# A change to a kernel

A Trainium2 kernel in Tile. Each change is traced through the code before it is run; then its result is given, and at the end why.

## The inputs

The reference program's inputs, by name, type and shape:

~~~text
L0_attn_hidden_states: float32 [1, 2048, 1024]
L0_attn_wq: float32 [1024, 1024]
L0_attn_bq: float32 [1024]
L0_attn_wk: float32 [1024, 1024]
L0_attn_bk: float32 [1024]
L0_attn_wv: float32 [1024, 1024]
L0_attn_bv: float32 [1024]
L0_attn_wl: float32 [1024, 1024]
L0_attn_bl: float32 [1024]
L0_ffn_w1: float32 [2752, 1024]
L0_ffn_w2: float32 [2752, 1024]
L0_ffn_w3: float32 [1024, 2752]
~~~

## The kernel

This version passes the check below.

~~~python
import math
from contextlib import ExitStack
import numpy as np
import concourse.bass as bass
import concourse.tile as tile
from concourse import mybir
from concourse.bass import ts
from concourse.masks import make_identity
from concourse._compat import with_exitstack
FP = mybir.dt.float32
AF = mybir.ActivationFunctionType
ALU = mybir.AluOpType
AX = mybir.AxisListType
PSUM = bass.MemoryType.PSUM
P = 128
S = 2048
E = 1024
NH = 32
D = 32
F = 2752
EPS = 1e-5
BLOCK = 64
KC = E // P
NT = S // P
NFULL = F // P
HALF = F - NFULL * P
TB = 512
NTB = S // TB
GROUPS = [list(range(g, min(g + 4, NFULL + 1))) for g in range(0, NFULL + 1, 4)]
BIG = float(2.0**100)
NF4_CODE = np.array(
    [-1.0, -0.6961928009986877, -0.5250730514526367, -0.39491748809814453,
     -0.28444138169288635, -0.18477343022823334, -0.09105003625154495, 0.0,
     0.07958029955625534, 0.16093020141124725, 0.24611230194568634,
     0.33791524171829224, 0.44070982933044434, 0.5626170039176941,
     0.7229568362236023, 1.0],
    dtype=np.float32,
)
NF4_BOUNDS = (NF4_CODE[:-1] + NF4_CODE[1:]) * np.float32(0.5)
NNEG = 7
@with_exitstack
def preln_block_kernel(
    ctx: ExitStack,
    tc: tile.TileContext,
    x: bass.AP,
    wqT: bass.AP,
    wkT: bass.AP,
    wvT: bass.AP,
    qb: bass.AP,
    kb: bass.AP,
    vb: bass.AP,
    w1: bass.AP,
    w2: bass.AP,
    w3: bass.AP,
    out: bass.AP,
):
    nc = tc.nc
    xf = x.flatten_outer_dims()
    of = out.flatten_outer_dims()
    const = ctx.enter_context(tc.tile_pool(name="const", bufs=1))
    ident = const.tile([P, P], FP, name="ident")
    make_identity(nc, ident)
    eps = const.tile([P, 1], FP, name="eps")
    nc.gpsimd.memset(eps, EPS)
    mhalf = const.tile([P, 1], FP, name="mhalf")
    nc.gpsimd.memset(mhalf, -0.5)
    edge = const.tile([P, 15], FP, name="edge")
    for i, b in enumerate(NF4_BOUNDS):
        e = np.nextafter(b, np.float32(1)) if i < NNEG else b
        nc.gpsimd.memset(edge[:, i : i + 1], -float(e) * BIG)
    x1d = [tc.dram_tile([P, E], FP, name=f"x1d{i}") for i in range(NT)]
    xTd = [tc.dram_tile([P, KC, TB], FP, name=f"xTd{t}") for t in range(NTB)]
    wd = {}
    dqp = ctx.enter_context(tc.tile_pool(name="dq", bufs=2))
    fs = ctx.enter_context(tc.tile_pool(name="fs", bufs=2))
    pools = {}
    def mean_var(pool, src, dst):
        st = pool.tile([P, 2, 6], FP, tag="st", name="st")
        for j in range(2):
            nc.vector.bn_stats(st[:, j, :], src[:, ts(j, 512)])
        nc.vector.bn_aggr(dst, st.rearrange("p a b -> p (a b)"))
    def inv_std(dst, var):
        nc.gpsimd.tensor_tensor(dst, var, eps, ALU.add)
        nc.gpsimd.tensor_tensor(dst, dst, mhalf, ALU.pow)
    jobs = []
    for g in GROUPS:
        for c in g:
            jobs += [("1", c), ("2", c)] if c < NFULL else [("12", c)]
        jobs += [("3", c) for c in g]
    def load_w(kind, c):
        h0, hn = c * P, min(P, F - c * P)
        t = dqp.tile([P, E], FP, tag="wn", name="wn")
        if kind == "3":
            nc.sync.dma_start(
                t[:, : KC * hn].rearrange("p (k h) -> p k h", h=hn),
                w3[:, h0 : h0 + hn].rearrange("(k p) h -> p k h", p=P),
            )
        elif kind == "12":
            nc.sync.dma_start(t[:hn, :], w1[h0 : h0 + hn, :])
            nc.sync.dma_start(t[hn : 2 * hn, :], w2[h0 : h0 + hn, :])
        else:
            nc.sync.dma_start(t, (w1 if kind == "1" else w2)[h0 : h0 + hn, :])
        return t
    def dequant(kind, c, wn):
        hn = min(P, F - c * P)
        n = KC * hn if kind == "3" else E
        nb = n // BLOCK
        v = wn[:, :n]
        v3 = v.rearrange("p (b e) -> p b e", e=BLOCK)
        am = fs.tile([P, 16], FP, tag="am", name="am")[:, :nb]
        rc = fs.tile([P, 16], FP, tag="rc", name="rc")[:, :nb]
        nc.vector.tensor_reduce(am, v3, AX.X, ALU.max, apply_absolute_value=True)
        nc.vector.scalar_tensor_tensor(rc, am, 0.0, am, ALU.is_equal, ALU.add)
        nc.vector.reciprocal(rc, rc)
        nc.vector.tensor_tensor(v3, v3, rc.unsqueeze(2).to_broadcast([P, nb, BLOCK]), ALU.mult)
        yield
        r = dqp.tile([P, E], FP, tag="r", name="r")[:, :n]
        for i in range(15):
            t = dqp.tile([P, E], FP, tag="sg", name="sg", bufs=3)[:, :n]
            nc.scalar.activation(t, v, AF.Identity, bias=edge[:, i : i + 1], scale=BIG)
            code = float(NF4_CODE[i + 1])
            if i == 0:
                nc.vector.tensor_scalar(r, t, code, -1.0, ALU.min, ALU.max)
            else:
                nc.vector.scalar_tensor_tensor(r, t, code, r, ALU.min, ALU.max)
            yield
        r3 = r.rearrange("p (b e) -> p b e", e=BLOCK)
        nc.vector.tensor_tensor(r3, r3, am.unsqueeze(2).to_broadcast([P, nb, BLOCK]), ALU.mult)
        yield
        q = hn if kind == "3" else P
        d = tc.dram_tile([q, KC, P], FP, name=f"wd{kind}_{c}")
        o = dqp.tile([P, KC, P], FP, tag="wo", name="wo")
        for half in range(2):
            pt = pools["psum"](half)
            for k in range(4):
                j = 4 * half + k
                nc.tensor.transpose(pt[:q, k, :], r[:, j * q : (j + 1) * q], ident)
            nc.scalar.copy(o[:q, ts(half, 4), :], pt[:q])
            yield
        nc.scalar.dma_start(d, o[:q])
        wd[kind, c] = d
    def background():
        ahead = load_w(*jobs[0])
        for n, (kind, c) in enumerate(jobs):
            wn = ahead
            if n + 1 < len(jobs):
                ahead = load_w(*jobs[n + 1])
            yield from dequant(kind, c, wn)
    bg = background()
    def advance(n):
        for _ in range(n):
            next(bg, None)
    def until(kind, c):
        while (kind, c) not in wd:
            next(bg)
    with ExitStack() as s1:
        wpool = s1.enter_context(tc.tile_pool(name="wqkv", bufs=1))
        work = s1.enter_context(tc.tile_pool(name="work", bufs=1))
        small = s1.enter_context(tc.tile_pool(name="small", bufs=2))
        ps_pj = s1.enter_context(tc.tile_pool(name="ps_pj", bufs=2, space=PSUM))
        ps_at = s1.enter_context(tc.tile_pool(name="ps_at", bufs=1, space=PSUM))
        def psum_w(half):
            if half == 0:
                pools["pt"] = ps_pj.tile([P, KC, P], FP, tag="pj", name="ptw")
            return pools["pt"][:, ts(half, 4), :]
        pools["psum"] = psum_w
        xt = {}
        def load_x(i):
            xt[i] = work.tile([P, E], FP, tag="x", name="xt", bufs=4)
            nc.sync.dma_start(xt[i], xf[ts(i, P), :])
        for i in range(2):
            load_x(i)
        biases = []
        for nm, b in (("qb", qb), ("kb", kb), ("vb", vb)):
            t = wpool.tile([P, 32], FP, tag=nm, name=nm)
            for g in range(4):
                nc.scalar.dma_start(t[g * 32 : (g + 1) * 32, :], b)
            biases.append(t)
        qb_sb, kb_sb, vb_sb = biases
        ws = []
        for nm, w in (("wq", wqT), ("wk", wkT), ("wv", wvT)):
            t = wpool.tile([P, KC, E], FP, tag=nm, name=nm)
            for k in range(KC):
                nc.sync.dma_start(t[:, k, :], w[ts(k, P), :])
            ws.append(t)
        wq_sb, wk_sb, wv_sb = ws
        def normed(src):
            mv = small.tile([P, 2], FP, tag="mv", name="mv")
            rs = small.tile([P, 1], FP, tag="rs", name="rs")
            mean_var(small, src, mv)
            inv_std(rs, mv[:, 1:2])
            xn = work.tile([P, E], FP, tag="xn", name="xn")
            nc.vector.tensor_scalar(xn, src, mv[:, 0:1], rs, ALU.subtract, ALU.mult)
            return xn
        def transposed(xn, tag, split=False):
            t = work.tile([P, KC, P], FP, tag=tag, name=tag, bufs=2)
            pt = ps_pj.tile([P, KC, P], FP, tag="pj", name="pt")
            for k in range(KC):
                nc.tensor.transpose(pt[:, k, :], xn[:, ts(k, P)], ident)
            nc.scalar.copy(t, pt)
            if not split:
                return t
            tV = work.tile([P, KC, P], FP, tag="xnV", name="xnV")
            nc.scalar.copy(
                tV.rearrange("p k (c m) -> p k c m", c=4),
                pt.rearrange("p k (m c) -> p k c m", c=4),
            )
            return t, tV
        def project(pj, lhsT, w, n):
            for k in range(KC):
                nc.tensor.matmul(
                    pj[:, ts(n, 512)],
                    lhsT[:, k, :],
                    w[:, k, ts(n, 512)],
                    start=(k == 0),
                    stop=(k == KC - 1),
                )
        def new_pj(nm):
            return ps_pj.tile([P, E], FP, tag="pj", name=nm)
        def qk_half(t, pj, n):
            nc.vector.transpose(
                t.rearrange("p s h -> p h s")[:, ts(n, 16), :],
                pj[:, ts(n, 512)].rearrange("p (h d) -> p h d", d=D),
            )
        def add_bias(t, b):
            nc.vector.tensor_tensor(t, t, b.unsqueeze(1).to_broadcast([P, 32, 32]), ALU.add)
        def scores(at, qd, kd, part):
            for s in range(16 * part, 16 * part + 16):
                c, s4 = s % 4, s // 4
                for g in range(4):
                    r = slice(g * 32, (g + 1) * 32)
                    nc.tensor.matmul(
                        at[c * 32 : (c + 1) * 32, g, s4 * 32 : (s4 + 1) * 32],
                        qd[r, s, :],
                        kd[r, s, :],
                        start=True,
                        stop=True,
                    )
        def softmax_T(at):
            sc = at[:, :, 0:256].rearrange("p g (s t) -> p g s t", t=NH)
            mx = small.tile([P, 4, 8], FP, tag="mx", name="mx")
            nc.vector.tensor_reduce(mx, sc, AX.X, ALU.max)
            pr = work.tile([P, 32, NH], FP, tag="pr", name="pr")
            nc.vector.tensor_tensor(
                pr.rearrange("p (g s) t -> p g s t", g=4),
                sc,
                mx.unsqueeze(3).to_broadcast([P, 4, 8, NH]),
                ALU.subtract,
            )
            nc.scalar.activation(pr, pr, AF.Exp, scale=1.0 / math.sqrt(D))
            sm = small.tile([P, 32], FP, tag="sm", name="sm")
            nc.vector.tensor_reduce(sm, pr, AX.X, ALU.add)
            nc.vector.reciprocal(sm, sm)
            nc.vector.tensor_tensor(pr, pr, sm.unsqueeze(2).to_broadcast([P, 32, NH]), ALU.mult)
            prT = work.tile([P, 32, NH], FP, tag="prT", name="prT")
            nc.vector.transpose(prT, pr)
            return prT
        def context(at, prT, vd, part):
            for s4 in range(4 * part, 4 * part + 4):
                for g in range(4):
                    m = 8 * g + s4
                    for c in range(4):
                        r = slice(c * 32, (c + 1) * 32)
                        nc.tensor.matmul(
                            at[g * 32 : (g + 1) * 32, c, s4 * 32 : (s4 + 1) * 32],
                            prT[r, m, :],
                            vd[r, m, :],
                            start=True,
                            stop=True,
                        )
        def residual(i, at):
            cx = work.tile([P, E], FP, tag="cx", name="cx")
            nc.vector.transpose(
                cx.rearrange("p (h d) -> p d h", d=D),
                at[:, :, 0:256].rearrange("p c (s d) -> p d s c", d=D),
            )
            x1 = work.tile([P, E], FP, tag="x1", name="x1", bufs=2)
            nc.vector.tensor_tensor(x1, xt.pop(i), cx, ALU.add)
            nc.sync.dma_start(x1d[i], x1)
            return x1
        def keep_T(i, xn):
            t = transposed(xn, "xT")
            nc.scalar.dma_start(xTd[i // 4][:, :, ts(i % 4, P)], t)
        xnT, xnV = transposed(normed(xt[0]), "xnT", split=True)
        prev = None
        for i in range(NT + 1):
            if i + 2 < NT:
                load_x(i + 2)
            go = i < NT
            if go:
                pq = new_pj("pq")
                project(pq, xnT, wq_sb, 0)
            if prev is not None:
                at = ps_at.tile([P, 4, 512], FP, tag="at", name="sc")
                scores(at, prev[0], prev[1], 0)
            if go:
                project(pq, xnT, wq_sb, 1)
            if prev is not None:
                scores(at, prev[0], prev[1], 1)
            if go:
                qd = work.tile([P, 32, NH], FP, tag="qd", name="qd")
                qk_half(qd, pq, 0)
                qk_half(qd, pq, 1)
                advance(5)
            if prev is not None:
                prT = softmax_T(at)
            if go:
                add_bias(qd, qb_sb)
                pk = new_pj("pk")
                project(pk, xnT, wk_sb, 0)
                advance(2)
                project(pk, xnT, wk_sb, 1)
                kd = work.tile([P, 32, NH], FP, tag="kd", name="kd")
                qk_half(kd, pk, 0)
                qk_half(kd, pk, 1)
                add_bias(kd, kb_sb)
                advance(4)
            if i + 1 < NT:
                xn = normed(xt[i + 1])
            if prev is not None:
                at = ps_at.tile([P, 4, 512], FP, tag="at", name="cx")
                context(at, prT, prev[2], 0)
            if go:
                pv = new_pj("pv")
                project(pv, xnV, wv_sb, 0)
            if prev is not None:
                context(at, prT, prev[2], 1)
                x1 = residual(i - 1, at)
            if go:
                advance(2)
                project(pv, xnV, wv_sb, 1)
                vd = work.tile([P, 32, D], FP, tag="vd", name="vd")
                nc.vector.transpose(
                    vd.rearrange("p m d -> p d m"), pv.rearrange("p (t d) -> p d t", d=D)
                )
                add_bias(vd, vb_sb)
            if i + 1 < NT:
                xnT, xnV = transposed(xn, "xnT", split=True)
            if prev is not None:
                keep_T(i - 1, normed(x1))
            advance(6)
            prev = (qd, kd, vd) if go else None
    big = ctx.enter_context(tc.tile_pool(name="big", bufs=1, reuse_waits="tile"))
    wT = ctx.enter_context(tc.tile_pool(name="wT", bufs=1, reuse_waits="tile"))
    hp = ctx.enter_context(tc.tile_pool(name="hp", bufs=2, reuse_waits="tile"))
    ps_gu = ctx.enter_context(tc.tile_pool(name="ps_gu", bufs=4, space=PSUM, reuse_waits="tile"))
    ps_tr = ctx.enter_context(tc.tile_pool(name="ps_tr", bufs=1, space=PSUM, reuse_waits="tile"))
    ps_po = ctx.enter_context(tc.tile_pool(name="ps_po", bufs=3, space=PSUM, reuse_waits="tile"))
    pools["psum"] = lambda half: ps_tr.tile([P, 4, P], FP, tag="tr", name="ptw")
    xT = []
    for tb in range(NTB):
        t = big.tile([P, KC, TB], FP, tag=f"xT{tb}", name=f"xT{tb}")
        nc.sync.dma_start(t, xTd[tb])
        xT.append(t)
    def load_wT(kind, c):
        until(kind, c)
        d = wd[kind, c]
        if kind == "3":
            t = wT.tile([P, E], FP, tag="w3T", name="w3T", bufs=6)
            src = d.rearrange("p k d -> p (k d)")
            if c == NFULL:
                for half in range(2):
                    nc.sync.dma_start(t[ts(half, HALF), :], src)
            else:
                nc.sync.dma_start(t, src)
        else:
            t = wT.tile([P, KC, P], FP, tag="w12T", name="w12T", bufs=4)
            nc.sync.dma_start(t, d)
        return t
    RATE = 0.72
    owed = 0.0
    def spent(us):
        nonlocal owed
        owed += us * RATE
        n = int(owed)
        owed -= n
        advance(n)
    def gate_up(pp, w, tb):
        for k in range(KC):
            nc.tensor.matmul(pp, w[:, k, :], xT[tb][:, k, :], start=(k == 0), stop=(k == KC - 1))
    def hidden(c, tbp):
        hs = []
        if c < NFULL:
            w1T, w2T = load_wT("1", c), load_wT("2", c)
            for tb in (2 * tbp, 2 * tbp + 1):
                pg = ps_gu.tile([P, TB], FP, tag="gu", name="pg")
                pu = ps_gu.tile([P, TB], FP, tag="gu", name="pu")
                gate_up(pg, w1T, tb)
                gate_up(pu, w2T, tb)
                si = hp.tile([P, TB], FP, tag="si", name="si")
                nc.scalar.activation(si, pg, AF.Silu)
                h = hp.tile([P, TB], FP, tag="h", name="h", bufs=10)
                nc.vector.tensor_tensor(h, si, pu, ALU.mult)
                hs.append(h)
                spent(13.7)
        else:
            w = load_wT("12", c)
            si = hp.tile([P, TB], FP, tag="si", name="si")
            h = hp.tile([P, TB], FP, tag="h", name="h", bufs=10)
            for j in range(2):
                pp = ps_gu.tile([P, TB], FP, tag="gu", name="pgu")
                gate_up(pp, w, 2 * tbp + j)
                r = ts(j, HALF)
                nc.scalar.activation(si[r, :], pp[:HALF, :], AF.Silu)
                nc.vector.tensor_tensor(h[r, :], si[r, :], pp[HALF:, :], ALU.mult)
            hs = [h, h]
        return hs
    def down(g, tbp, hs):
        w3T = {c: load_wT("3", c) for c in g}
        full = [c for c in g if c < NFULL]
        last = g is GROUPS[-1]
        for q in range(4):
            at = []
            for j in range(2):
                i = 8 * tbp + 4 * j + q
                a = hp.tile([P, E], FP, tag="acc", name="acc", bufs=4)
                nc.sync.dma_start(a, x1d[i])
                at.append((i, a))
            for n in range(2):
                pos = []
                for j in range(2):
                    po = ps_po.tile([P, 512], FP, tag="po", name="po")
                    for c in full:
                        nc.tensor.matmul(
                            po,
                            hs[c][j][:, ts(q, P)],
                            w3T[c][:, ts(n, 512)],
                            start=(c == g[0]),
                            stop=(c == g[-1]),
                        )
                    pos.append(po)
                if g[-1] == NFULL:
                    for j in range(2):
                        r = ts(j, HALF)
                        nc.tensor.matmul(
                            pos[j],
                            hs[NFULL][j][r, ts(q, P)],
                            w3T[NFULL][r, ts(n, 512)],
                            start=False,
                            stop=True,
                        )
                for j in range(2):
                    a = at[j][1][:, ts(n, 512)]
                    nc.vector.tensor_tensor(a, a, pos[j], ALU.add)
                spent(1.7 * len(full))
            for i, a in at:
                nc.sync.dma_start(of[ts(i, P), :] if last else x1d[i], a)
    late = None
    for g in GROUPS:
        for tbp in range(2):
            hs = {}
            for c in g:
                hs[c] = hidden(c, tbp)
                if late is not None:
                    down(*late)
                    late = None
            late = (g, tbp, hs)
    down(*late)
_OUTS = [((1, S, E), "float32")]
def kernel(**inputs):
    import numpy as _np
    import concourse.bacc as _bacc
    import concourse.tile as _tile
    from concourse import mybir as _mybir
    from concourse.bass_utils import run_bass_kernel_spmd as _run
    a = {k: _np.asarray(v) for k, v in inputs.items()}
    given = {
        "x": a["L0_attn_hidden_states"],
        "wqT": a["L0_attn_wq"].T,
        "wkT": a["L0_attn_wk"].T,
        "wvT": a["L0_attn_wv"].T,
        "qb": a["L0_attn_bq"].reshape(NH, D).T,
        "kb": a["L0_attn_bk"].reshape(NH, D).T,
        "vb": a["L0_attn_bv"].reshape(NH, D),
        "w1": a["L0_ffn_w1"],
        "w2": a["L0_ffn_w2"],
        "w3": a["L0_ffn_w3"],
    }
    nc = _bacc.Bacc("TRN2", target_bir_lowering=False, num_devices=1)
    arrays, args = {}, []
    for name, v in given.items():
        v = _np.ascontiguousarray(v)
        arrays[f"in_{name}_dram"] = v
        args.append(nc.dram_tensor(f"in_{name}_dram", v.shape, _mybir.dt.from_np(v.dtype), kind="ExternalInput").ap())
    for i, (shape, dtype) in enumerate(_OUTS):
        dt = _mybir.dt.from_np(_np.dtype(dtype))
        args.append(nc.dram_tensor(f"out_{i}_dram", shape, dt, kind="ExternalOutput").ap())
    with _tile.TileContext(nc) as tc:
        preln_block_kernel(tc, *args)
    r = _run(nc, [arrays], core_ids=[0])
    got = tuple(r.results[0][f"out_{i}_dram"] for i in range(len(_OUTS)))
    return got[0]
~~~

## The check

Each version is built for the chip and then run in the instruction-level simulator with its race detector on. The run must end, and the outputs must be finite and agree with the reference within bounds. A version can fail by a data race, a semaphore race, a deadlock, NaN or inf, wrong values, a read of memory that it has not written, or a refusal by the build. The simulator fills memory that was never written with NaN and refuses most reads of bytes that still belong to an earlier tile. Tile gives a tile its slot at its first write; tiles of one tag take their slots in the order in which the code first writes them, while other ready work may be reordered; a deadlock over slots is found when the kernel is built.

## Change 1, to the kernel above

~~~diff
--- before.py
+++ after.py
@@ -25,7 +25,9 @@
 NFULL = F // P
 HALF = F - NFULL * P
 TB = 512
-NTB = S // TB
+NTBP = S // (2 * TB)
+RATE = 0.78
+XOPS = ("B11", "B12", "B21", "B22", "T1", "T2", "T3", "T4")
 GROUPS = [list(range(g, min(g + 4, NFULL + 1))) for g in range(0, NFULL + 1, 4)]
 BIG = float(2.0**100)
 NF4_CODE = np.array(
@@ -69,11 +71,15 @@
         e = np.nextafter(b, np.float32(1)) if i < NNEG else b
         nc.gpsimd.memset(edge[:, i : i + 1], -float(e) * BIG)
     x1d = [tc.dram_tile([P, E], FP, name=f"x1d{i}") for i in range(NT)]
-    xTd = [tc.dram_tile([P, KC, TB], FP, name=f"xTd{t}") for t in range(NTB)]
+    xd = {
+        (op, t): tc.dram_tile([P, 4, TB], FP, name=f"xd{op}_{t}")
+        for op in XOPS
+        for t in range(NTBP)
+    }
     wd = {}
     dqp = ctx.enter_context(tc.tile_pool(name="dq", bufs=2))
     fs = ctx.enter_context(tc.tile_pool(name="fs", bufs=2))
-    pools = {}
+    hook = {}
     def mean_var(pool, src, dst):
         st = pool.tile([P, 2, 6], FP, tag="st", name="st")
         for j in range(2):
@@ -101,72 +107,98 @@
         else:
             nc.sync.dma_start(t, (w1 if kind == "1" else w2)[h0 : h0 + hn, :])
         return t
-    def dequant(kind, c, wn):
+    wops = {}
+    def finish(kind, c, v):
         hn = min(P, F - c * P)
-        n = KC * hn if kind == "3" else E
-        nb = n // BLOCK
-        v = wn[:, :n]
-        v3 = v.rearrange("p (b e) -> p b e", e=BLOCK)
-        am = fs.tile([P, 16], FP, tag="am", name="am")[:, :nb]
-        rc = fs.tile([P, 16], FP, tag="rc", name="rc")[:, :nb]
-        nc.vector.tensor_reduce(am, v3, AX.X, ALU.max, apply_absolute_value=True)
-        nc.vector.scalar_tensor_tensor(rc, am, 0.0, am, ALU.is_equal, ALU.add)
-        nc.vector.reciprocal(rc, rc)
-        nc.vector.tensor_tensor(v3, v3, rc.unsqueeze(2).to_broadcast([P, nb, BLOCK]), ALU.mult)
-        yield
-        r = dqp.tile([P, E], FP, tag="r", name="r")[:, :n]
-        for i in range(15):
-            t = dqp.tile([P, E], FP, tag="sg", name="sg", bufs=3)[:, :n]
-            nc.scalar.activation(t, v, AF.Identity, bias=edge[:, i : i + 1], scale=BIG)
-            code = float(NF4_CODE[i + 1])
-            if i == 0:
-                nc.vector.tensor_scalar(r, t, code, -1.0, ALU.min, ALU.max)
-            else:
-                nc.vector.scalar_tensor_tensor(r, t, code, r, ALU.min, ALU.max)
-            yield
-        r3 = r.rearrange("p (b e) -> p b e", e=BLOCK)
-        nc.vector.tensor_tensor(r3, r3, am.unsqueeze(2).to_broadcast([P, nb, BLOCK]), ALU.mult)
-        yield
         q = hn if kind == "3" else P
-        d = tc.dram_tile([q, KC, P], FP, name=f"wd{kind}_{c}")
-        o = dqp.tile([P, KC, P], FP, tag="wo", name="wo")
+        if kind != "2":
+            wops["t"] = dqp.tile([P, 8, 4, P], FP, tag="wop", name="wop", bufs=1)
+        o = wops["t"]
+        first = 2 if kind == "2" else 0
         for half in range(2):
-            pt = pools["psum"](half)
+            pt = hook["psum"](half)
             for k in range(4):
                 j = 4 * half + k
-                nc.tensor.transpose(pt[:q, k, :], r[:, j * q : (j + 1) * q], ident)
-            nc.scalar.copy(o[:q, ts(half, 4), :], pt[:q])
-            yield
-        nc.scalar.dma_start(d, o[:q])
+                nc.tensor.transpose(pt[:q, k, :], v[:, j * q : (j + 1) * q], ident)
+            nc.scalar.copy(o[:q, first + half], pt[:q])
+        if kind == "1":
+            return
+        if kind == "2":
+            a11, a12, a21, a22, s1, s2, s3, s4 = (o[:, n] for n in range(8))
+            nc.vector.tensor_tensor(s1, a21, a22, ALU.add)
+            nc.vector.tensor_tensor(s2, s1, a11, ALU.subtract)
+            nc.vector.tensor_tensor(s3, a11, a21, ALU.subtract)
+            nc.vector.tensor_tensor(s4, a12, s2, ALU.subtract)
+        n = 8 if kind == "2" else 2
+        d = tc.dram_tile([q, n, 4, P], FP, name=f"wd{kind}_{c}")
+        nc.sync.dma_start(d, o[:q, :n])
         wd[kind, c] = d
+    pending = []
+    def flush():
+        while pending:
+            finish(*pending.pop())
     def background():
         ahead = load_w(*jobs[0])
         for n, (kind, c) in enumerate(jobs):
             wn = ahead
-            if n + 1 < len(jobs):
-                ahead = load_w(*jobs[n + 1])
-            yield from dequant(kind, c, wn)
+            w = KC * min(P, F - c * P) if kind == "3" else E
+            nb = w // BLOCK
+            v = wn[:, :w]
+            v3 = v.rearrange("p (b e) -> p b e", e=BLOCK)
+            am = fs.tile([P, 16], FP, tag="am", name="am")[:, :nb]
+            rc = fs.tile([P, 16], FP, tag="rc", name="rc")[:, :nb]
+            nc.vector.tensor_reduce(am, v3, AX.X, ALU.max, apply_absolute_value=True)
+            nc.vector.scalar_tensor_tensor(rc, am, 0.0, am, ALU.is_equal, ALU.add)
+            nc.vector.reciprocal(rc, rc)
+            nc.vector.tensor_tensor(v3, v3, rc.unsqueeze(2).to_broadcast([P, nb, BLOCK]), ALU.mult)
+            yield
+            r = dqp.tile([P, E], FP, tag="r", name="r", bufs=1)[:, :w]
+            for i in range(15):
+                t = dqp.tile([P, E], FP, tag="sg", name="sg")[:, :w]
+                nc.scalar.activation(t, v, AF.Identity, bias=edge[:, i : i + 1], scale=BIG)
+                code = float(NF4_CODE[i + 1])
+                if i == 0:
+                    nc.vector.tensor_scalar(r, t, code, -1.0, ALU.min, ALU.max)
+                else:
+                    nc.vector.scalar_tensor_tensor(r, t, code, r, ALU.min, ALU.max)
+                if i == 12:
+                    flush()
+                    if n + 1 < len(jobs):
+                        ahead = load_w(*jobs[n + 1])
+                yield
+            nc.vector.tensor_tensor(
+                v3,
+                r.rearrange("p (b e) -> p b e", e=BLOCK),
+                am.unsqueeze(2).to_broadcast([P, nb, BLOCK]),
+                ALU.mult,
+            )
+            pending.append((kind, c, v))
+            yield
     bg = background()
     def advance(n):
         for _ in range(n):
             next(bg, None)
     def until(kind, c):
         while (kind, c) not in wd:
-            next(bg)
+            if next(bg, flush) is flush:
+                flush()
     with ExitStack() as s1:
         wpool = s1.enter_context(tc.tile_pool(name="wqkv", bufs=1))
         work = s1.enter_context(tc.tile_pool(name="work", bufs=1))
         small = s1.enter_context(tc.tile_pool(name="small", bufs=2))
-        ps_pj = s1.enter_context(tc.tile_pool(name="ps_pj", bufs=2, space=PSUM))
+        ps_pj = s1.enter_context(tc.tile_pool(name="ps_pj", bufs=1, space=PSUM))
         ps_at = s1.enter_context(tc.tile_pool(name="ps_at", bufs=1, space=PSUM))
+        s1.enter_context(tc.manual_schedule(engines={nc.tensor.engine}))
+        def two_banks(which, nm):
+            return ps_pj.tile([P, E], FP, tag=f"pj{which}", name=nm)
         def psum_w(half):
             if half == 0:
-                pools["pt"] = ps_pj.tile([P, KC, P], FP, tag="pj", name="ptw")
-            return pools["pt"][:, ts(half, 4), :]
-        pools["psum"] = psum_w
+                hook["pt"] = two_banks("B", "ptw")
+            return hook["pt"][:, ts(half, 512)].rearrange("p (k h) -> p k h", h=P)
+        hook["psum"] = psum_w
         xt = {}
         def load_x(i):
-            xt[i] = work.tile([P, E], FP, tag="x", name="xt", bufs=4)
+            xt[i] = work.tile([P, E], FP, tag="x", name="xt", bufs=2)
             nc.sync.dma_start(xt[i], xf[ts(i, P), :])
         for i in range(2):
             load_x(i)
@@ -180,32 +212,36 @@
         ws = []
         for nm, w in (("wq", wqT), ("wk", wkT), ("wv", wvT)):
             t = wpool.tile([P, KC, E], FP, tag=nm, name=nm)
-            for k in range(KC):
-                nc.sync.dma_start(t[:, k, :], w[ts(k, P), :])
+            for n in range(2 if nm == "wq" else 1):
+                m = 512 if nm == "wq" else E
+                for k in range(KC):
+                    nc.sync.dma_start(t[:, k, ts(n, m)], w[ts(k, P), ts(n, m)])
             ws.append(t)
         wq_sb, wk_sb, wv_sb = ws
-        def normed(src):
+        def normed(src, dst):
             mv = small.tile([P, 2], FP, tag="mv", name="mv")
             rs = small.tile([P, 1], FP, tag="rs", name="rs")
             mean_var(small, src, mv)
             inv_std(rs, mv[:, 1:2])
-            xn = work.tile([P, E], FP, tag="xn", name="xn")
-            nc.vector.tensor_scalar(xn, src, mv[:, 0:1], rs, ALU.subtract, ALU.mult)
-            return xn
-        def transposed(xn, tag, split=False):
-            t = work.tile([P, KC, P], FP, tag=tag, name=tag, bufs=2)
-            pt = ps_pj.tile([P, KC, P], FP, tag="pj", name="pt")
+            nc.vector.tensor_scalar(dst, src, mv[:, 0:1], rs, ALU.subtract, ALU.mult)
+            return dst
+        def normed_x(i):
+            return normed(xt.pop(i), work.tile([P, E], FP, tag="xn", name="xn"))
+        def transposed(xn, which):
+            pt = two_banks(which, "pt").rearrange("p (k t) -> p k t", t=P)
             for k in range(KC):
                 nc.tensor.transpose(pt[:, k, :], xn[:, ts(k, P)], ident)
-            nc.scalar.copy(t, pt)
-            if not split:
-                return t
-            tV = work.tile([P, KC, P], FP, tag="xnV", name="xnV")
+            return pt
+        def inputs_T(xn):
+            pt = transposed(xn, "B")
+            xnT = work.tile([P, KC, P], FP, tag="xnT", name="xnT")
+            nc.scalar.copy(xnT, pt)
+            xnV = work.tile([P, KC, P], FP, tag="xnV", name="xnV")
             nc.scalar.copy(
-                tV.rearrange("p k (c m) -> p k c m", c=4),
+                xnV.rearrange("p k (c m) -> p k c m", c=4),
                 pt.rearrange("p k (m c) -> p k c m", c=4),
             )
-            return t, tV
+            return xnT, xnV
         def project(pj, lhsT, w, n):
             for k in range(KC):
                 nc.tensor.matmul(
@@ -215,8 +251,6 @@
                     start=(k == 0),
                     stop=(k == KC - 1),
                 )
-        def new_pj(nm):
-            return ps_pj.tile([P, E], FP, tag="pj", name=nm)
         def qk_half(t, pj, n):
             nc.vector.transpose(
                 t.rearrange("p s h -> p h s")[:, ts(n, 16), :],
@@ -269,105 +303,139 @@
                             stop=True,
                         )
         def residual(i, at):
-            cx = work.tile([P, E], FP, tag="cx", name="cx")
+            cx = work.tile([P, 32, NH], FP, tag="pr", name="cx").rearrange("p a b -> p (a b)")
             nc.vector.transpose(
                 cx.rearrange("p (h d) -> p d h", d=D),
                 at[:, :, 0:256].rearrange("p c (s d) -> p d s c", d=D),
             )
-            x1 = work.tile([P, E], FP, tag="x1", name="x1", bufs=2)
-            nc.vector.tensor_tensor(x1, xt.pop(i), cx, ALU.add)
+            xr = work.tile([P, E], FP, tag="xr", name="xr")
+            nc.sync.dma_start(xr, xf[ts(i, P), :])
+            x1 = work.tile([P, E], FP, tag="x1", name="x1")
+            nc.vector.tensor_tensor(x1, xr, cx, ALU.add)
             nc.sync.dma_start(x1d[i], x1)
-            return x1
-        def keep_T(i, xn):
-            t = transposed(xn, "xT")
-            nc.scalar.dma_start(xTd[i // 4][:, :, ts(i % 4, P)], t)
-        xnT, xnV = transposed(normed(xt[0]), "xnT", split=True)
-        prev = None
+            return normed(x1, x1)
+        even = {}
+        def keep_T(i, x1n, which):
+            t = work.tile([P, 2, 4, P], FP, tag=f"xT{i % 2}", name="xT")
+            nc.scalar.copy(t.rearrange("p a k t -> p (a k) t"), transposed(x1n, which))
+            cols = ts(i // 2 % 4, P)
+            tbp = i // 8
+            names = ("B11", "B21") if i % 2 == 0 else ("B12", "B22")
+            for n in range(2):
+                nc.sync.dma_start(xd[names[n], tbp][:, :, cols], t[:, n])
+            if i % 2 == 0:
+                even["t"] = t
+                return
+            b11, b21 = even["t"][:, 0], even["t"][:, 1]
+            b12, b22 = t[:, 0], t[:, 1]
+            u = work.tile([P, 4, 4, P], FP, tag="xU", name="xU")
+            nc.vector.tensor_tensor(u[:, 0], b12, b11, ALU.subtract)
+            nc.vector.tensor_tensor(u[:, 1], b22, u[:, 0], ALU.subtract)
+            nc.vector.tensor_tensor(u[:, 2], b22, b12, ALU.subtract)
+            nc.vector.tensor_tensor(u[:, 3], b21, u[:, 1], ALU.subtract)
+            for n in range(4):
+                nc.sync.dma_start(xd[f"T{n + 1}", tbp][:, :, cols], u[:, n])
+        xnT, xnV = inputs_T(normed_x(0))
+        prev = x1n = None
         for i in range(NT + 1):
             if i + 2 < NT:
                 load_x(i + 2)
             go = i < NT
-            if go:
-                pq = new_pj("pq")
-                project(pq, xnT, wq_sb, 0)
             if prev is not None:
                 at = ps_at.tile([P, 4, 512], FP, tag="at", name="sc")
+            if go:
+                pq = two_banks("A", "pq")
+                project(pq, xnT, wq_sb, 0)
+                qd = work.tile([P, 32, NH], FP, tag="qd", name="qd", bufs=2)
+                qk_half(qd, pq, 0)
+            flush()
+            if go:
+                project(pq, xnT, wq_sb, 1)
+                qk_half(qd, pq, 1)
+            if prev is not None:
                 scores(at, prev[0], prev[1], 0)
             if go:
-                project(pq, xnT, wq_sb, 1)
+                advance(3)
+                add_bias(qd, qb_sb)
+                pk = two_banks("B", "pk")
+                project(pk, xnT, wk_sb, 0)
+            if x1n is not None:
+                keep_T(i - 2, x1n, "A" if go else "B")
             if prev is not None:
                 scores(at, prev[0], prev[1], 1)
-            if go:
-                qd = work.tile([P, 32, NH], FP, tag="qd", name="qd")
-                qk_half(qd, pq, 0)
-                qk_half(qd, pq, 1)
-                advance(5)
-            if prev is not None:
                 prT = softmax_T(at)
             if go:
-                add_bias(qd, qb_sb)
-                pk = new_pj("pk")
-                project(pk, xnT, wk_sb, 0)
                 advance(2)
                 project(pk, xnT, wk_sb, 1)
                 kd = work.tile([P, 32, NH], FP, tag="kd", name="kd")
                 qk_half(kd, pk, 0)
                 qk_half(kd, pk, 1)
                 add_bias(kd, kb_sb)
+            if i + 1 < NT:
+                xn = normed_x(i + 1)
+            if go:
                 advance(4)
-            if i + 1 < NT:
-                xn = normed(xt[i + 1])
-            if prev is not None:
-                at = ps_at.tile([P, 4, 512], FP, tag="at", name="cx")
-                context(at, prT, prev[2], 0)
-            if go:
-                pv = new_pj("pv")
+                pv = two_banks("A", "pv")
                 project(pv, xnV, wv_sb, 0)
             if prev is not None:
-                context(at, prT, prev[2], 1)
-                x1 = residual(i - 1, at)
+                cx = ps_at.tile([P, 4, 512], FP, tag="at", name="cx")
+                context(cx, prT, prev[2], 0)
+            if i + 1 < NT:
+                nextT = inputs_T(xn)
             if go:
-                advance(2)
+                advance(4)
                 project(pv, xnV, wv_sb, 1)
+            if prev is not None:
+                context(cx, prT, prev[2], 1)
+                x1n = residual(i - 1, cx)
+            if go:
                 vd = work.tile([P, 32, D], FP, tag="vd", name="vd")
                 nc.vector.transpose(
                     vd.rearrange("p m d -> p d m"), pv.rearrange("p (t d) -> p d t", d=D)
                 )
                 add_bias(vd, vb_sb)
+                advance(3)
+            prev = (qd, kd, vd) if go else None
             if i + 1 < NT:
-                xnT, xnV = transposed(xn, "xnT", split=True)
-            if prev is not None:
-                keep_T(i - 1, normed(x1))
-            advance(6)
-            prev = (qd, kd, vd) if go else None
-    big = ctx.enter_context(tc.tile_pool(name="big", bufs=1, reuse_waits="tile"))
-    wT = ctx.enter_context(tc.tile_pool(name="wT", bufs=1, reuse_waits="tile"))
-    hp = ctx.enter_context(tc.tile_pool(name="hp", bufs=2, reuse_waits="tile"))
-    ps_gu = ctx.enter_context(tc.tile_pool(name="ps_gu", bufs=4, space=PSUM, reuse_waits="tile"))
+                xnT, xnV = nextT
+        keep_T(NT - 1, x1n, "B")
+    opp = ctx.enter_context(tc.tile_pool(name="op", bufs=1, reuse_waits="tile"))
+    wT = ctx.enter_context(tc.tile_pool(name="wT", bufs=2, reuse_waits="tile"))
+    hp = ctx.enter_context(tc.tile_pool(name="hp", bufs=1, reuse_waits="tile"))
+    ps_z = ctx.enter_context(tc.tile_pool(name="ps_z", bufs=2, space=PSUM, reuse_waits="tile"))
+    ps_q = ctx.enter_context(tc.tile_pool(name="ps_q", bufs=2, space=PSUM, reuse_waits="tile"))
+    ps_r = ctx.enter_context(tc.tile_pool(name="ps_r", bufs=1, space=PSUM, reuse_waits="tile"))
     ps_tr = ctx.enter_context(tc.tile_pool(name="ps_tr", bufs=1, space=PSUM, reuse_waits="tile"))
-    ps_po = ctx.enter_context(tc.tile_pool(name="ps_po", bufs=3, space=PSUM, reuse_waits="tile"))
-    pools["psum"] = lambda half: ps_tr.tile([P, 4, P], FP, tag="tr", name="ptw")
-    xT = []
-    for tb in range(NTB):
-        t = big.tile([P, KC, TB], FP, tag=f"xT{tb}", name=f"xT{tb}")
-        nc.sync.dma_start(t, xTd[tb])
-        xT.append(t)
-    def load_wT(kind, c):
-        until(kind, c)
-        d = wd[kind, c]
-        if kind == "3":
-            t = wT.tile([P, E], FP, tag="w3T", name="w3T", bufs=6)
-            src = d.rearrange("p k d -> p (k d)")
-            if c == NFULL:
-                for half in range(2):
-                    nc.sync.dma_start(t[ts(half, HALF), :], src)
-            else:
-                nc.sync.dma_start(t, src)
+    ps_po = ctx.enter_context(tc.tile_pool(name="ps_po", bufs=2, space=PSUM, reuse_waits="tile"))
+    hook["psum"] = lambda half: ps_tr.tile([P, 4, P], FP, tag="tr", name="ptw")
+    ctx.enter_context(tc.manual_schedule(engines={nc.tensor.engine}))
+    ops = {}
+    def load_op(name, tbp):
+        tag = "T1" if name == "B12" else name
+        t = opp.tile([P, 4, TB], FP, tag=tag, name=f"x{name}")
+        nc.sync.dma_start(t, xd[name, tbp])
+        ops[tag] = (name, tbp, t)
+    def op(name, tbp):
+        tag = "T1" if name == "B12" else name
+        if ops.get(tag, (None, None))[:2] != (name, tbp):
+            load_op(name, tbp)
+        return ops[tag][2]
+    def load_w12(c, plain=False):
+        until("2", c)
+        t = wT.tile([P, 7, 4, P], FP, tag="w12", name="w12")
+        if plain:
+            nc.sync.dma_start(t[:, 0:4], wd["2", c][:, 0:4])
         else:
-            t = wT.tile([P, KC, P], FP, tag="w12T", name="w12T", bufs=4)
-            nc.sync.dma_start(t, d)
+            nc.sync.dma_start(t[:, 0:2], wd["2", c][:, 0:2])
+            nc.sync.dma_start(t[:, 2:7], wd["2", c][:, 3:8])
         return t
-    RATE = 0.72
+    def load_w3(c):
+        until("3", c)
+        t = wT.tile([P, E], FP, tag="w3", name="w3", bufs=5)
+        src = wd["3", c].rearrange("p a k d -> p (a k d)")
+        for r in (ts(0, HALF), ts(1, HALF)) if c == NFULL else (slice(0, P),):
+            nc.sync.dma_start(t[r, :], src)
+        return t
     owed = 0.0
     def spent(us):
         nonlocal owed
@@ -375,50 +443,103 @@
         n = int(owed)
         owed -= n
         advance(n)
-    def gate_up(pp, w, tb):
-        for k in range(KC):
-            nc.tensor.matmul(pp, w[:, k, :], xT[tb][:, k, :], start=(k == 0), stop=(k == KC - 1))
-    def hidden(c, tbp):
+    def new_h():
+        return hp.tile([P, TB], FP, tag="h", name="h", bufs=10)
+    def mm4(dst, w, xop, start, stop):
+        for k in range(4):
+            nc.tensor.matmul(
+                dst,
+                w[:, k, :],
+                xop[:, k, :],
+                start=start and k == 0,
+                stop=stop and k == 3,
+                skip_group_check=True,
+            )
+    def plain_block(c, tbp):
+        w = load_w12(c, plain=True)
         hs = []
-        if c < NFULL:
-            w1T, w2T = load_wT("1", c), load_wT("2", c)
-            for tb in (2 * tbp, 2 * tbp + 1):
-                pg = ps_gu.tile([P, TB], FP, tag="gu", name="pg")
-                pu = ps_gu.tile([P, TB], FP, tag="gu", name="pu")
-                gate_up(pg, w1T, tb)
-                gate_up(pu, w2T, tb)
-                si = hp.tile([P, TB], FP, tag="si", name="si")
-                nc.scalar.activation(si, pg, AF.Silu)
-                h = hp.tile([P, TB], FP, tag="h", name="h", bufs=10)
-                nc.vector.tensor_tensor(h, si, pu, ALU.mult)
-                hs.append(h)
-                spent(13.7)
-        else:
-            w = load_wT("12", c)
+        for j in range(2):
+            zs = []
+            for m in range(2):
+                z = ps_z.tile([P, TB], FP, tag="z", name="z")
+                mm4(z, w[:, 2 * m], op(f"B1{j + 1}", tbp), True, False)
+                mm4(z, w[:, 2 * m + 1], op(f"B2{j + 1}", tbp), False, True)
+                zs.append(z)
             si = hp.tile([P, TB], FP, tag="si", name="si")
-            h = hp.tile([P, TB], FP, tag="h", name="h", bufs=10)
-            for j in range(2):
-                pp = ps_gu.tile([P, TB], FP, tag="gu", name="pgu")
-                gate_up(pp, w, 2 * tbp + j)
-                r = ts(j, HALF)
-                nc.scalar.activation(si[r, :], pp[:HALF, :], AF.Silu)
-                nc.vector.tensor_tensor(h[r, :], si[r, :], pp[HALF:, :], ALU.mult)
-            hs = [h, h]
+            nc.scalar.activation(si, zs[0], AF.Silu)
+            h = new_h()
+            nc.vector.tensor_tensor(h, si, zs[1], ALU.mult)
+            hs.append(h)
+            spent(13.7)
         return hs
+    class Unit:
+        A = {1: 0, 2: 1, 3: 6, 4: 2, 5: 3, 6: 4, 7: 5}
+        B = {1: "B11", 2: "B21", 3: "B22", 4: "T4", 5: "T1", 6: "T2", 7: "T3"}
+        def __init__(self, c, tbp):
+            self.c, self.tbp = c, tbp
+            self.w = load_w12(c)
+        def mul(self, n, dst, start, stop):
+            mm4(dst, self.w[:, self.A[n]], op(self.B[n], self.tbp), start, stop)
+            spent(3.43)
+        def first(self):
+            self.z = ps_z.tile([P, TB], FP, tag="z", name="z")
+            self.mul(1, self.z, True, False)
+            self.g0 = hp.tile([P, TB], FP, tag="g0", name="g0", bufs=2)
+            nc.scalar.copy(self.g0, self.z)
+        def middle(self):
+            q = self.q = ps_q.tile([P, TB], FP, tag="q", name="q")
+            self.mul(7, q, True, False)
+            self.mul(6, self.z, False, False)
+            u2 = self.u2 = hp.tile([P, TB], FP, tag="u2", name="u2", bufs=2)
+            nc.scalar.copy(u2, self.z)
+            r = ps_r.tile([P, TB], FP, tag="r", name="rr")
+            self.mul(2, r, True, True)
+            nc.vector.tensor_tensor(self.g0, self.g0, r, ALU.add)
+            nc.scalar.activation(self.g0, self.g0, AF.Silu)
+            self.mul(5, self.z, False, False)
+            u4 = hp.tile([P, TB], FP, tag="u4", name="u4")
+            nc.scalar.copy(u4, self.z)
+            self.h = [new_h(), new_h()]
+            nc.vector.tensor_tensor(self.h[1], u4, q, ALU.add)
+        def last(self):
+            self.mul(3, self.z, False, True)
+            si = hp.tile([P, TB], FP, tag="si", name="si")
+            nc.scalar.activation(si, self.z, AF.Silu)
+            nc.vector.tensor_tensor(self.h[1], self.h[1], si, ALU.mult)
+            self.mul(4, self.q, False, True)
+            nc.vector.tensor_tensor(self.h[0], self.u2, self.q, ALU.add)
+            nc.vector.tensor_tensor(self.h[0], self.h[0], self.g0, ALU.mult)
+            return self.h
+    class Half:
+        def __init__(self, tbp):
+            until("12", NFULL)
+            self.tbp = tbp
+            self.w = wT.tile([P, 7, 4, P], FP, tag="w12", name="w12h")
+            nc.sync.dma_start(self.w[:, 0:2], wd["12", NFULL])
+            self.si = hp.tile([P, TB], FP, tag="si", name="si")
+            self.h = new_h()
+        def part(self, j):
+            z = ps_z.tile([P, TB], FP, tag="z", name="z")
+            mm4(z, self.w[:, 0], op(f"B1{j + 1}", self.tbp), True, False)
+            mm4(z, self.w[:, 1], op(f"B2{j + 1}", self.tbp), False, True)
+            r = ts(j, HALF)
+            nc.scalar.activation(self.si[r, :], z[:HALF, :], AF.Silu)
+            nc.vector.tensor_tensor(self.h[r, :], self.si[r, :], z[HALF:, :], ALU.mult)
+            spent(6.87)
     def down(g, tbp, hs):
-        w3T = {c: load_wT("3", c) for c in g}
+        w3T = {c: load_w3(c) for c in g}
         full = [c for c in g if c < NFULL]
         last = g is GROUPS[-1]
         for q in range(4):
             at = []
-            for j in range(2):
-                i = 8 * tbp + 4 * j + q
-                a = hp.tile([P, E], FP, tag="acc", name="acc", bufs=4)
+            for j in (1, 0):
+                i = 8 * tbp + 2 * q + j
+                a = hp.tile([P, E], FP, tag="acc", name="acc", bufs=3)
                 nc.sync.dma_start(a, x1d[i])
-                at.append((i, a))
+                at.append((i, j, a))
             for n in range(2):
                 pos = []
-                for j in range(2):
+                for i, j, a in at:
                     po = ps_po.tile([P, 512], FP, tag="po", name="po")
                     for c in full:
                         nc.tensor.matmul(
@@ -427,35 +548,52 @@
                             w3T[c][:, ts(n, 512)],
                             start=(c == g[0]),
                             stop=(c == g[-1]),
+                            skip_group_check=True,
                         )
                     pos.append(po)
                 if g[-1] == NFULL:
-                    for j in range(2):
+                    for (i, j, a), po in zip(at, pos):
                         r = ts(j, HALF)
                         nc.tensor.matmul(
-                            pos[j],
-                            hs[NFULL][j][r, ts(q, P)],
+                            po,
+                            hs[NFULL][r, ts(q, P)],
                             w3T[NFULL][r, ts(n, 512)],
                             start=False,
                             stop=True,
+                            skip_group_check=True,
                         )
-                for j in range(2):
-                    a = at[j][1][:, ts(n, 512)]
-                    nc.vector.tensor_tensor(a, a, pos[j], ALU.add)
+                for (i, j, a), po in zip(at, pos):
+                    nc.vector.tensor_tensor(a[:, ts(n, 512)], a[:, ts(n, 512)], po, ALU.add)
                 spent(1.7 * len(full))
-            for i, a in at:
+            for i, j, a in at:
                 nc.sync.dma_start(of[ts(i, P), :] if last else x1d[i], a)
-    late = None
-    for g in GROUPS:
-        for tbp in range(2):
-            hs = {}
-            for c in g:
-                hs[c] = hidden(c, tbp)
-                if late is not None:
-                    down(*late)
-                    late = None
-            late = (g, tbp, hs)
-    down(*late)
+    passes = []
+    for n, g in enumerate(GROUPS):
+        for tbp in (0, 1) if n % 2 == 0 else (1, 0):
+            passes.append((g, tbp))
+    units = [(c, tbp) for g, tbp in passes for c in g if 0 < c < NFULL or tbp == 1 and c == 0]
+    hs = {0: plain_block(0, 0)}
+    now = Unit(*units.pop(0))
+    now.first()
+    for g, tbp in passes:
+        half = None
+        while now is not None and now.tbp == tbp and now.c in g:
+            unit = now
+            unit.middle()
+            now = Unit(*units.pop(0)) if units else None
+            if g[-1] == NFULL and now is not None and now.tbp != tbp or now is None:
+                half = Half(tbp)
+                half.part(0)
+            else:
+                now.first()
+            hs[unit.c] = unit.last()
+        if half is not None:
+            half.part(1)
+            hs[NFULL] = half.h
+            if now is not None:
+                now.first()
+        down(g, tbp, hs)
+        hs = {}
 _OUTS = [((1, S, E), "float32")]
 def kernel(**inputs):
     import numpy as _np
~~~

### Trace

1. The diff, in order.
   - Constants: `NTB` becomes `NTBP`; `XOPS` names eight DRAM operands; `xd` replaces `xTd`.
   - Dequant: `finish`, `pending` and `flush` split off the transposes. Tag `wop` has one buffer, `r` one, `sg` two; `wn` keeps two.
   - Phase 1 PSUM: tags `pjA` and `pjB`, two banks each, beside `at`; the tensor engine goes under `manual_schedule`.
   - Phase 1 SBUF: `x` has 2 buffers, `xr` reloads x, `cx` shares tag `pr`, `keep_T` forms T1 to T4.
   - Phase 2 pools: `opp`, `wT` (default `bufs=2`), `hp`, `ps_z`, `ps_q`, `ps_r`, `ps_tr`, `ps_po`, with `manual_schedule` again.
   - Phase 2 code: `Unit` (seven products), `plain_block`, `Half`, `down`, and a new pass loop.

2. PSUM totals. Phase 1: 2 + 2 + 4 = 8 banks. Phase 2: z 2, q 2, r 1, tr 1, po 2 = 8. The Trainium skill gives eight banks, so both fit.

3. SBUF in phase 1, bytes per partition.
   - wqkv: 98304 + 384 for biases.
   - work: x 8192, xn, xnT, xnV 12288, qd 8192, kd, vd, pr, prT 16384, xr, x1 8192, xT0, xT1 8192, xU 8192 = 69632.
   - dq: wn 8192, r 4096, sg 8192, wop 16384 = 36864.
   - const about 640, small about 768, fs 256.
   - The sum is 206848 against about 212992 (208 KiB), and it is below the old total.
   - Phase 2: op 56 KiB, w12 28, w3 20, hp 44, dq 36, about 185 KiB. Both fit.

4. Does a background flush take `pjB` while `pk` is open? `pk` is open across `advance(2)`.
   - One job takes 17 calls; the append is call 17m and the inner `if i == 12: flush()` is call 17m+14. An iteration makes 3+2+4+4+3 = 16 calls, and the explicit `flush()` comes after call 16i.
   - m=1: appended at 17, inner flush at 31, the second call of iteration 1's last `advance(3)`. `pk` is closed by then.
   - m=2: inner flush at 48, again in the last `advance(3)`.
   - m=3: the explicit flush after call 64 comes before 65. m=14: 238, flushed after 240. m=15: 255, flushed at i=16.
   - No inner flush with a job pending falls in calls 16i+4 or 16i+5, so this closes.

5. Phase 1 slots. `pq` takes A, is read by both `qk_half`, then `keep_T(i - 2, x1n, "A" if go else "B")` takes A, then `pv`. B goes ptw, pk, `inputs_T`. Each holder's reads precede the next holder's PE writes. `at` is sc, then cx, with `prT` formed between. `xt.pop` leaves the two x buffers free in turn. No cycle here.

6. Algebra. `wd["2", c]` holds a11, a12, a21, a22, s1..s4; the load keeps 0, 1, then 3..7, so w is a11, a12, a22, s1, s2, s3, s4. Map `A` gives 1:a11, 2:a12, 3:s4, 4:a22, 5:s1, 6:s2, 7:s3, which agrees.
   - `u[:, 0]`=B12−B11, T2=B22−T1, T3=B22−B12, T4=B21−T2.
   - g0=P1+P2 is the even gate. z=P1+P6 is u2; adding P5 gives u4; u4+P7 is the odd up. z+P3 is the odd gate. q=P7+P4 and u2+q is the even up. These are the Winograd identities with T4 negated.
   - Reading z in mid-group leaves the bits alone: the Trainium skill allows a synchronised read of a partial sum, and later matmuls have `start=False` in a bank with no other group.

7. Tag T1 shared with B12. `op` reloads whenever `(name, tbp)` differs, so each use gets the right bytes. At a token switch `now.first()` loads only a new B11, while `unit.last()` still asks for its own B22 and T4. This closes.

8. Tag `si`, one buffer. `Half.si` is first written in `part(0)` and again in `part(1)`, with `unit.last()`'s `si` between. ACT is outside the manual set, so part 1's activation can go first. Its z comes from the slot part 0 frees, and PE's `mul(3)` and `mul(4)` do not need that `si`. No necessary cycle.

9. Tag `w12`, two buffers: `t = wT.tile([P, 7, 4, P], FP, tag="w12", name="w12")`, and in Half `self.w = wT.tile([P, 7, 4, P], FP, tag="w12", name="w12h")`. Neither overrides `bufs=2`.
   - First trips: plain_block(0,0) and Unit(1,0) fill both; Unit(2,0), made after `unit.middle()` of (1,0), takes the plain one's slot. Unit n and unit n+1 are then the two live.
   - Middle trip, c=9: the same pair, and the next unit's load waits only for the previous unit's `last()`, already earlier on PE.

10. The last group is `[20, 21]` with n=5, odd, so the order is tbp 1, then tbp 0. The units are (20,1) and (20,0). In pass tbp=1:
    - `unit` = (20,1), `unit.middle()` runs; its w is in one slot, still needed by `self.mul(3, ...)` and `self.mul(4, ...)` in `last()`.
    - `now = Unit(*units.pop(0))` makes (20,0), whose `load_w12` writes the second slot. It is needed until (20,0)'s own `last()`.
    - `g[-1] == NFULL and now is not None and now.tbp != tbp` is 21==21 and 0!=1: true. `half = Half(tbp)` makes a third w12 tile and starts its DMA.
    - `half.part(0)` then puts on PE `mm4(z, self.w[:, 0], ...)`, before `hs[unit.c] = unit.last()`.

11. Can the third tile get a slot? First writes of one tag follow code order: (20,1), (20,0), Half.
    - The first slot is freed after (20,1)'s `mul(3)` and `mul(4)`; the second after (20,0)'s `last()`, one pass later.
    - Both lie on PE after `part(0)`, and `tc.manual_schedule(engines={nc.tensor.engine})` covers phase 2, so PE keeps the written order.
    - `part(0)` waits for Half's DMA, the DMA for a slot, the slot for `mul(4)`, and `mul(4)` stands behind `part(0)`. The ring is closed.
    - In pass tbp=0, `now` is None and only two are live, so the ring exists at tbp=1 only, which is always executed.

12. Remaining places. `h`: at most 8 in a four-unit pass, 10 buffers. `acc` 3: two per q, freed by their store. `w3` 5 against at most 4 per group. `g0` and `u2` with two each hold unit and successor. Half's operands write and read equal start partitions, with z as the only PSUM input. Nothing earlier fails.

13. Weighing. The arithmetic, banks and space hold. The one fault is the third live `w12` tile in the last group's tbp=1 pass, which no PE order as written can resolve. The only doubt is whether the manual schedule lets PE move `last()` ahead of `part(0)`; its plain sense is that it does not. The forecast is a slot deadlock, found when the kernel is built.

Verdict before the run: it deadlocks (chance of passing: 8 in 100).

### Result

The version deadlocked.

~~~text
DeadlockException: Deadlock detected!
Tile xB11_14440 (needed by I-14441, InstDMACopy from kernel.py::416) is waiting for a slot of tag 'B11' of pool 'op' (bufs=1); all of that tag's slots are held by xB11_13879.
Tile xB21_14572 (needed by I-14573, InstDMACopy from kernel.py::416) is waiting for a slot of tag 'B21' of pool 'op' (bufs=1); all of that tag's slots are held by xB21_14044.
Tile xB22_14606 (needed by I-14607, InstDMACopy from kernel.py::416) is waiting for a slot of tag 'B22' of pool 'op' (bufs=1); all of that tag's slots are held by xB22_14073.
Tile xT4_14615 (needed by I-14616, InstDMACopy from kernel.py::416) is waiting for a slot of tag 'T4' of pool 'op' (bufs=1); all of that tag's slots are held by xT4_14082.
Tile w12h_14398 (needed by I-14399, InstDMACopy from kernel.py::518) is waiting for a slot of tag 'w12' of pool 'wT' (bufs=2); all of that tag's slots are held by w12_14217, w12_14395.
Tile acc_14492 (needed by I-14493, InstDMACopy from kernel.py::538) is waiting for a slot of tag 'acc' (without tag= or offset=, a tile's tag is its name) of pool 'hp' (bufs=3); all of that tag's slots are held by acc_14468, acc_14470, acc_14490.
Tile xT1_14580 (needed by I-14581, InstDMACopy from kernel.py::416) is waiting for a slot of tag 'T1' of pool 'op' (bufs=1); all of that tag's slots are held by xB12_14427.
If the tiles on a line above must be live at the same time, raise bufs= for their tag or give some of them another tag.
  line 626, in kernel: with _tile.TileContext(nc) as tc:
~~~

## Trying a fix

Steps 10 and 11 found this fault: `w12h_14398` waits for tag `w12` (bufs=2), held by `w12_14217`, unit (20,1), and `w12_14395`, unit (20,0). A repair must supply a third slot; a separate tag sized for the two blocks `Half` loads needs only 4 KiB.

~~~diff
--- before.py
+++ after.py
@@ -515,5 +515,5 @@
             until("12", NFULL)
             self.tbp = tbp
-            self.w = wT.tile([P, 7, 4, P], FP, tag="w12", name="w12h")
+            self.w = wT.tile([P, 2, 4, P], FP, tag="w12h", name="w12h", bufs=1)
             nc.sync.dma_start(self.w[:, 0:2], wd["12", NFULL])
             self.si = hp.tile([P, TB], FP, tag="si", name="si")
~~~

With its own slot, the `Half` load needs no release from a `Unit`, so `part(0)` can run before `last()`. The second `Half` comes after the first one's `part(1)`, so one buffer serves. Phase 2 grows from about 185 to 189 KiB, which fits. The single `si` buffer still lets `part(1)` run ahead of the activation in `last()`. Values and the mid-group PSUM reads, not simulated before, are the remaining risk. Chance of passing: 84 in 100.

The patched version passed the check.

The pass shows that a slot apart from the two of `w12` is enough for `Half`, and that `si` with one buffer closes no second ring; the patched version was not run on a chip. The patch cures the fault for the check: no order is added, and the early `Unit` and the place of `part(0)` stay. It gives up 4 KiB per partition. The words "must supply a third slot" above are too strict: in the pass that closes the ring, building the next `Unit` only after `unit.last()` would leave two `w12` tiles live at once.

## Why change 1 failed

The deciding rule is the settled slot rule, first write in code order within a tag, together with `tc.manual_schedule(engines={nc.tensor.engine})`, which keeps the tensor engine in written order.

Before the change, `hidden` loaded its weights at its start and wrote all their matmuls before the next chunk's load. Tag `w12T` had four buffers for at most two tiles per chunk, and no manual schedule held that engine.

On a chip. The build stops while the instructions are being ordered, so no program exists and nothing reaches a chip.

The trace in hindsight. The forecast before the run was right, by the right cause: steps 10 and 11 decided it.

Step 12 is false in "Half's operands write and read equal start partitions". For j = 0, `z[HALF:, :]` starts at 64 while `h[r, :]` and `si[r, :]` start at 0; for j = 1 the activation reads `z[:HALF, :]` at 0 and writes `si` at 64. This did not bear on the result.

The deadlock settles step 13's doubt about the engine's written order. The patched version keeps the order `part(0)`, `last()`, `part(1)` and the one buffer of `si`, so its pass agrees with step 8's closure.

To carry over. When a software-pipelined loop builds its next unit early and one engine is held to written order, count the live tiles of each tag on the exceptional last-group pass as well as on ordinary trips. Check that no slot a new tile needs waits for work of that engine which is written after the tile's first use on that engine.
